# A change to a kernel

A Trainium2 kernel in raw Bass. Each change is traced through the code before it is run; then its result is given, and at the end why.

## The inputs

The reference program's inputs, by name, type and shape:

~~~text
x: float32 [16, 256, 128]
ctx_768: float32 [16, 64, 96]
mask_1x1xSxS2_bk0: bool [1, 1, 256, 64]
g_xattn: float32 [4]
g_ffn: float32 [4]
L0_xattn_Wq: float32 [128, 512]
L0_xattn_Wk: float32 [96, 512]
L0_xattn_Wv: float32 [96, 512]
L0_xattn_Wo: float32 [512, 128]
L0_xattn_bo: float32 [128]
L0_ffn_gate_w: float32 [8, 128]
L0_ffn_down_w: float32 [8, 64, 128]
L0_ffn_down_b: float32 [8, 64]
L0_ffn_up_w: float32 [8, 128, 64]
L0_ffn_up_b: float32 [8, 128]
L1_xattn_wq: float32 [128, 128]
L1_xattn_bq: float32 [128]
L1_xattn_wk: float32 [96, 128]
L1_xattn_bk: float32 [128]
L1_xattn_wv: float32 [96, 128]
L1_xattn_bv: float32 [128]
L1_xattn_wo: float32 [128, 128]
L1_xattn_bo: float32 [128]
L1_ffn_router_w: float32 [128, 8]
L1_ffn_router_b: float32 [8]
L1_ffn_we_gate: float32 [8, 128, 128]
L1_ffn_we_up: float32 [8, 128, 128]
L1_ffn_we_down: float32 [8, 128, 128]
L2_xattn_Wq: float32 [128, 1024]
L2_xattn_Wk: float32 [96, 1024]
L2_xattn_Wv: float32 [96, 1024]
L2_xattn_Wo: float32 [1024, 128]
L2_xattn_bo: float32 [128]
L2_ffn_gate_w: float32 [8, 128]
L2_ffn_gate_bias: float32 [8]
L2_ffn_w1: float32 [8, 128, 128]
L2_ffn_w3: float32 [8, 128, 128]
L2_ffn_w2: float32 [8, 128, 128]
L2_ffn_sw1: float32 [256, 128]
L2_ffn_sw3: float32 [256, 128]
L2_ffn_sw2: float32 [128, 256]
L3_xattn_ln_gamma: float32 [128]
L3_xattn_ln_beta: float32 [128]
L3_xattn_Wq: float32 [128, 1024]
L3_xattn_Wkv: float32 [96, 2048]
L3_xattn_Wo: float32 [1024, 128]
L3_xattn_bo: float32 [128]
L3_ffn_clip_x: float32 [1]
L3_ffn_clip_down: float32 [1]
L3_ffn_w_gate: float32 [352, 128]
L3_ffn_w_up: float32 [352, 128]
L3_ffn_w_down: float32 [128, 352]
~~~

## The kernel

This version passes the check below. Parts that the changes do not touch are left out, as marked.

~~~python
from contextlib import ExitStack
import concourse.bass as bass
from concourse import mybir
F32 = mybir.dt.float32
BF16 = mybir.dt.bfloat16
F32R = mybir.dt.float32r
U8 = mybir.dt.uint8
ALU = mybir.AluOpType
ACT = mybir.ActivationFunctionType
AX = mybir.AxisListType
ds = bass.ds
P = 128
BATCHES = 16
SEQ = 256
D = 128
KEYS = 64
DC = 96
TILES = BATCHES * SEQ // P
BANK = 512
# ... lines 20 to 25 left out
NEG = -1e30
BIG = 3e38
class Layer:
    def __init__(self, l, H, dh, K, before):
        self.l, self.H, self.dh, self.K, self.scale = l, H, dh, K, dh ** -0.5
        self.C = H // 2
        self.halves = H * KEYS // BANK
        self.wchunks = H * dh // P
        self.tile0 = TILES * l
        self.half0 = TILES * sum(b.halves for b in before)
        self.fill0 = BATCHES * sum(b.halves for b in before)
        self.small = dh < KEYS
# ... lines 38 to 43 stand in the diff
FIRST, LAST = -5, 36
OPENING = (-5, -4, -3)
OPENING_EXPERT = {0: -5, 2: -4, 4: -3}
class Signals:
# ... lines 48 to 53 stand in the diff
        self.f0_loaded = sem("f0_loaded")
        self.f1_loaded = sem("f1_loaded")
        self.f2_loaded = sem("f2_loaded")
        self.f3_loaded = sem("f3_loaded")
        self.consts_made = sem("consts_made")
        self.consts2 = sem("consts2")
        self.tg_made = sem("tg_made")
        self.ctxT_done = sem("ctxT_done")
        self.ctxT_evac = sem("ctxT_evac")
        self.ctx_ones = sem("ctx_ones")
# ... lines 64 to 69 stand in the diff
        self.kT_done = sem("kT_done")
        self.wq1_copied = sem("wq1_copied")
        self.q1_done = sem("q1_done")
        self.q1_evac = sem("q1_evac")
        self.kbd_made = sem("kbd_made")
        self.q_round = sem("q_round")
        self.bq_made = sem("bq_made")
        self.mask_made = sem("mask_made")
# ... lines 78 to 145 left out
        self.sig_exp = sem("sig_exp")
# ... lines 147 to 189 left out
def link(eng, sm, count):
    def step_done(ins):
        count[0] += 1
        ins.then_inc(sm, 1)
        eng.wait_ge(sm, count[0])
    return step_done
def flamingo_program(nc, io):
    with ExitStack() as ctx:
# ... lines 198 to 201 left out
        def sem(name):
            return ctx.enter_context(nc.semaphore(name))
        S = [ps("S0", [P, 1024]), ps("S1", [P, 1024])]
        PT = ps("PT", [P, 1024])
        GV = ps("GV", [P, BANK])
        OX = ps("OX", [P, BANK])
        halves = lambda t: (t[:, 0:BANK], t[:, BANK:2 * BANK])
        m_banks = [halves(PT), halves(S[0])]
        n_banks = [(GV[:, :], OX[:, :]), halves(S[1])]
# ... lines 211 to 221 left out
        ctx_in = arena[:, 8192:8192 + 8 * DC].rearrange("p (n d) -> p n d", n=8)
        wv_in = sb("wv_in", [P, 1024])
        wo_in = sb("wo_in", [P, 1024])
        hid3 = arena[:, :].rearrange("p (c t) -> p c t", c=3)
        wT = arena[:, 4096:4096 + 8 * 322].rearrange("p (c k) -> p c k", c=8)
        M = sb("M", [P, 16, D])
# ... lines 228 to 234 left out
        gates_in = sb("gates_in", [P, 8])
        tg = sb("tg", [P, 8])
        bo_in = sb("bo_in", [P, 4, D])
        add_row = sb("add_row", [P, D])
        ln_g = sb("ln_g", [P, 1])
        ln_b = sb("ln_b", [P, 1])
        bq_in = sb("bq_in", [P, 1])
        hmask = sb("hmask", [P, 16])
        bq_scaled = sb("bq_scaled", [P, 1])
        kvm = arena[:, 0:16 * (DC + 1)].rearrange("p (h k) -> p h k", h=16)
        kT = M[:, 0:8, :].rearrange("p h d -> p (h d)")
        wq1 = M[:, 8, :]
        qT = sb("qT", [P, 2, P])
        mask_in = sb("mask_in", [P, 2, KEYS], U8)
        mask_f = sb("mask_f", [P, 2, KEYS])
        mask_add = sb("mask_add", [P, 2, KEYS], BF16)
        mask_row = sb("mask_row", [P, 2])
# ... lines 252 to 268 left out
        gw_in = sb("gw_in", [8, 2, D])
# ... lines 270 to 273 left out
        router_b = sb("router_b", [P, 8])
        gbias = sb("gbias", [P, 8])
# ... lines 276 to 308 left out
        clip_in = sb("clip_in", [P, 2])
        sig = sb("sig", [P, 2])
# ... lines 311 to 327 left out
        stored = [s.out_stored0, s.out_stored1]
        ffn_tiles = {1: 8, 2: 10}
        k0 = {1: 0, 2: GROUPS * 8}
        x_tok = io["x"].rearrange("b (h p) d -> p (b h) d", p=P)
        out_tok = io["out"].rearrange("b (h p) d -> p (b h) d", p=P)
        block = ctx.enter_context(nc.Block())
        @block.sync
# ... lines 335 to 355 stand in the diff
                    sp.wait_ge(s.mn_done, a.mn0)
                if l == 2:
                    sp.wait_ge(s.wq1_copied, 1)
                w = a.H * a.dh
                nm = ["Wq", "Wk", "Wv", "Wo"] if l != 1 else ["wq", "wk", "wv", "wo"]
                sp.dma_start(wq_in[:, 0:w], io[f"L{l}_xattn_{nm[0]}"]).then_inc(s.attn_w_loaded, 16)
                if l == 3:
                    sp.dma_start(wk_in[0:DC, 0:w], io["L3_xattn_Wkv"][:, 0:w]).then_inc(s.attn_w_loaded, 16)
                    sp.dma_start(wv_in[0:DC, 0:w], io["L3_xattn_Wkv"][:, w:2 * w]).then_inc(s.attn_w_loaded, 16)
                else:
                    sp.dma_start(wk_in[0:DC, 0:w], io[f"L{l}_xattn_{nm[1]}"]).then_inc(s.attn_w_loaded, 16)
                    sp.dma_start(wv_in[0:DC, 0:w], io[f"L{l}_xattn_{nm[2]}"]).then_inc(s.attn_w_loaded, 16)
                sp.dma_start(wo_in[:, 0:w].rearrange("p (c n) -> p c n", n=D),
                             io[f"L{l}_xattn_{nm[3]}"].rearrange("(c p) n -> p c n", p=P)).then_inc(s.attn_w_loaded, 16)
# ... lines 370 to 378 stand in the diff
            load(upb_in[:, :], io["L0_ffn_up_b"], s.f0_loaded)
            load(db_in[:, :], io["L0_ffn_down_b"].rearrange("(j e) c -> j (e c)", e=2), s.f0_loaded)
            for n, w in enumerate(("we_gate", "we_up", "we_down")):
                load(moe1[:, n, :, :], io["L1_ffn_" + w].rearrange("e d f -> d e f"), s.f1_loaded)
            load(router_w[:, :], io["L1_ffn_router_w"], s.f1_loaded)
            for n, w in enumerate(("w1", "w3", "w2")):
                load(moe2_in[:, n, 0:8, :], io["L2_ffn_" + w].rearrange("e f d -> f e d"), s.f2_loaded)
            load(moe2_in[:, 0, 8:10, :], io["L2_ffn_sw1"].rearrange("(e f) d -> f e d", f=P), s.f2_loaded)
            load(moe2_in[:, 1, 8:10, :], io["L2_ffn_sw3"].rearrange("(e f) d -> f e d", f=P), s.f2_loaded)
            load(moe2_in[:, 2, 8:10, :], io["L2_ffn_sw2"].rearrange("d (e f) -> d e f", f=P), s.f2_loaded)
            for n, w in enumerate(("w_gate", "w_up")):
                load(q_in[:, n, 0:2, :], io["L3_ffn_" + w][0:256, :].rearrange("(c p) d -> p c d", p=P), s.f3_loaded)
                load(q_in[0:96, n, 2, :], io["L3_ffn_" + w][256:352, :], s.f3_loaded)
            load(q_in[:, 2, :, :].rearrange("p c i -> p (c i)")[:, 0:352], io["L3_ffn_w_down"], s.f3_loaded)
            for a in ATTN[1:]:
                attention_weights(a)
            for g in range(GROUPS):
                sp.wait_ge(s.y_done, g + 1)
                sp.dma_start(out_tok[:, 4 * g:4 * g + 4, :], x[:, 4 * g:4 * g + 4, :]).then_inc(stored[g % 2], 16)
            for n in range(2):
                sp.wait_ge(stored[n], 16 * (GROUPS // 2))
        W_LOADS = [64, 160, 224, 288]
        @block.gpsimd
        def _(pool):
# ... lines 403 to 421 left out
            def attention(a):
                steps_of_layer = sum(TILES * (1 if b.l != 3 else 6) for b in ATTN[:a.l])
                per = 6 if a.l == 3 else 1
                def step(t, r, i, between=None):
# ... lines 426 to 432 left out
                    if is_tile(n):
                        j = r
                        done(pool, s.mv_done, a.tile0 + n)
                        pool.tensor_tensor(rstd[:, j, 0:1], mv[:, j, 1:2], eps[:, :], ALU.add).then_inc(s.rstd_step, 1)
# ... lines 437 to 439 left out
                        else:
# ... lines 441 to 446 left out
                            pool.tensor_tensor(rstd[:, j, 3:4], rstd[:, j, 3:4], eps[:, :], ALU.add).then_inc(s.rstd_step, 1)
# ... lines 448 to 452 left out
                    if is_tile(n):
                        done(pool, s.mv2_done, a.tile0 + n)
                        pool.tensor_tensor(rstd2[:, q, 0:1], mv2[:, q, 1:2], eps[:, :], ALU.add).then_inc(s.rstd2_step, 1)
# ... lines 456 to 458 left out
                    if is_tile(n):
                        done(pool, s.zinv_done, a.tile0 + n)
                        pr = probs[:, (r + 1) % 4, 0:a.H * KEYS].rearrange("p (h k) -> p h k", h=a.H)
                        z = zinv[:, (r + 1) % 2, 0:a.H].unsqueeze(2).to_broadcast([P, a.H, KEYS])
# ... lines 463 to 479 left out
            def moe_splits(l):
                E, K0 = ffn_tiles[l], k0[l]
                pool.wait_ge(s.xnT_copied, TILES * l)
                for g in range(2):
                    split_tokens(l, g, slice(g, g + 1))
# ... lines 485 to 489 left out
            step = attention(ATTN[0])
# ... lines 491 to 501 left out
            for g in range(2):
                split_tokens(0, g, slice(g, g + 1))
            pool.wait_ge(s.g_done, ATTN[1].gfill0)
# ... lines 505 to 511 left out
            pool.wait_ge(s.m_evac, ATTN[2].mn0)
            pool.wait_ge(s.mn_done, ATTN[2].mn0)
            step = attention(ATTN[1])
# ... lines 515 to 517 left out
            qround = link(pool, s.q_round, [0])
            pool.wait_ge(s.q_step, Q3["inverses"])
            for n in range(9):
                m = n if n < 6 else 6
                w = q_in[:, n // 3, n % 3, :]
                qround(pool.tensor_scalar(w, w, q_inv[:, m:m + 1], MAGIC, ALU.mult, ALU.add))
            qa = q_in[:, :, :, :].rearrange("p a c d -> p (a c d)")
            qround(pool.tensor_scalar(qa, qa, -MAGIC, QMAX, ALU.add, ALU.min))
            qround(pool.tensor_scalar(qa, qa, -QMAX - 1.0, None, ALU.max))
            step = attention(ATTN[2])
# ... lines 528 to 530 left out
            step = attention(ATTN[3])
# ... lines 532 to 542 left out
            def add_y(g, r):
                done(pool, s.y_mul, g)
                pool.tensor_tensor(x[:, ds(4 * g, 4), :], y[:, r, :, :], x[:, ds(4 * g, 4), :], ALU.add).then_inc(s.y_done, 1)
            for r in range(2):
                add_y(r, r)
            with pool.Fori(1, 4) as i:
                for r in range(2):
# ... lines 550 to 561 stand in the diff
                    n = a.prep0 + c
                    act.wait_ge(s.wt_done, n + 1)
                    act.activation(wT[:, c, 0:P + 2 * K], wT_bank(c)[:, 0:P + 2 * K], ACT.Copy).then_inc(s.wt_evac, 1)
                if between:
                    between()
                if a.small:
                    for q in range(2):
# ... lines 569 to 579 stand in the diff
                        ins.then_inc(sm, 1)
            def attention(a):
                routed, rt0 = a.l in (1, 2), TILES * (a.l - 1)
                def step(t, r, i, between=None):
                    n = t + 1
                    if is_tile(n):
                        done(act, s.sub_done, a.tile0 + n)
                        pr = probs[:, (r + 1) % 4, 0:a.H * KEYS]
                        act.activation(pr, pr, ACT.Exp).then_inc(s.exp_done, 1)
                    n = t + 3
                    if is_tile(n):
# ... lines 591 to 595 left out
                        if a.l == 3:
                            act.activation(dst, OX[:, 0:P], ACT.Identity, scale=ln_g[:, :], bias=ln_b[:, :]).then_inc(s.xT_evac, 1)
# ... lines 598 to 608 left out
                    def filled(k):
                        if r % 2 == 1:
                            pair, kk = i + (r + 5) // 4, k + (a.halves if r == 1 else 0)
                            if a.small or not is_pair(pair):
# ... lines 613 to 635 left out
                    if a.small and is_tile(t + 3):
                        done(act, s.q1_done, t + 3)
                        done(act, s.scores_done, a.tile0 + t + 1)
                        act.activation(qT[:, (r + 3) % 2, :], GV[:, 0:P], ACT.Identity, scale=a.scale, bias=bq_scaled[:, :]).then_inc(s.q1_evac, 1)
                    if between:
                        between()
                    filled(a.halves - 1)
                    if routed and is_tile(t - 3):
# ... lines 644 to 650 stand in the diff
            for q in range(2):
                act.wait_ge(s.w0_done, q + 1)
                dst = w_high[:, UP0:UP0 + BANK] if q == 0 else w0[:, 4:8, :].rearrange("p j n -> p (j n)")
                act.activation(dst, S[0][:, BANK * q:BANK * q + BANK], ACT.Copy).then_inc(s.w0_evac, 1)
            act.wait_ge(s.gwT_done, 1)
            act.activation(gw_db[:, :], GV[:, 0:20], ACT.Copy).then_inc(s.gwT_evac, 1)
            act.wait_ge(s.f0_logits, 1)
            act.activation(lg[0:16, 0, :], OX[0:16, 0:8], ACT.Copy, scale=1.0 / SEQ).then_inc(s.f0_lg, 1)
            act.wait_ge(s.route_step, ROUTE["exp0_ready"])
            act.activation(ra[0:16, 0, :], lg[0:16, 1, :], ACT.Exp).then_inc(s.f0_exp, 1)
            prep(ATTN[1])
# ... lines 662 to 697 left out
            step1 = attention(ATTN[1])
            opening(step1)
            steps(act, step1)
            def second_exp():
                act.wait_ge(s.route_step, ROUTE["exp1_ready"])
                act.activation(r2[:, :], r1[:, :], ACT.Exp).then_inc(s.route_exp, 1)
            prep(ATTN[2], second_exp)
            step2 = attention(ATTN[2])
# ... lines 706 to 713 left out
            act.activation(ra[:, :, :], lg[:, :, :], ACT.Exp).then_inc(s.route_exp, 1)
            prep(ATTN[3])
            step3 = attention(ATTN[3])
# ... lines 717 to 724 left out
            def gate3(g):
                act.activation(xnT[:, ds(g * BANK, BANK)], xnT[:, ds(g * BANK, BANK)], ACT.Identity,
                               scale=sx[:, 1:2], bias=magic[:, :]).then_inc(s.x_scaled, 1)
# ... lines 728 to 734 left out
            def silu_of(g, c):
# ... lines 736 to 738 left out
                act.activation(silu3[:, c, :], src, ACT.Silu, scale=gscale[:, c:c + 1]).then_inc(s.silu3_done, 1)
# ... lines 740 to 756 left out
            def scale_h2(g):
                hv = hid3[:, 2, g * BANK:(g + 1) * BANK]
                act.activation(hv, hv, ACT.Identity, scale=sx[:, 3:4], bias=magic[:, :]).then_inc(s.h2_scaled, 1)
# ... lines 760 to 763 left out
                act.activation(hq[:, g % 2, :, :], hid3[:, :, g * BANK:(g + 1) * BANK], ACT.Identity, bias=neg_magic[:, :]).then_inc(s.hq_made, 1)
            act.wait_ge(s.q3_step, Q3["h_scale"])
            scale_h2(0)
            for g in range(GROUPS):
                if g + 1 < GROUPS:
                    scale_h2(g + 1)
                integers_h(g)
# ... lines 771 to 784 stand in the diff
                dve.tensor_scalar(add_row[:, :], bo_in[:, a.l, :], tg[:, a.l:a.l + 1], 1.0 / a.H, ALU.mult, ALU.mult).then_inc(s.add_row_made, 1)
                dve.wait_ge(s.add_row_made, 2 * a.l + 1)
                row = N[DC:DC + 1, 0:a.H, :]
                bias = add_row[DC:DC + 1, :].unsqueeze(1).to_broadcast([1, a.H, D])
                if a.small:
                    dve.wait_ge(s.n_evac, a.mn0 + a.H // 8)
                    dve.tensor_tensor(row, row, bias, ALU.add).then_inc(s.add_row_made, 1)
                else:
                    dve.tensor_copy(row, bias).then_inc(s.add_row_made, 1)
            def attention(a):
                H = a.H
                W = H * KEYS
                def tokens(n):
                    return x[:, ds(n, 1), :].rearrange("p a d -> p (a d)")
                def step(t, r, i, between=None):
                    if is_tile(t - 1):
                        T, xt = a.tile0 + t - 1, tokens(t - 1)
                        dve.wait_ge(s.out_done, T + 1)
                        if a.l == 3:
                            dve.scalar_tensor_tensor(out=xt, in0=OX[:, 2 * P:3 * P], scalar=mask_row[:, (r + 1) % 2:(r + 1) % 2 + 1], in1=xt,
                                                     op0=ALU.add, op1=ALU.add).then_inc(s.x_done, 1)
                        else:
                            dve.tensor_tensor(xt, OX[:, 2 * P:3 * P], xt, ALU.add).then_inc(s.x_done, 1)
# ... lines 808 to 817 left out
                    if a.l == 3 and is_tile(t - 3):
                        dve.wait_ge(s.xn2_done, a.tile0 + t - 2)
                        dve.tensor_reduce(amax_x[:, ds(t - 3, 1)], xn2[:, (r + 1) % 2, :], AX.X, ALU.max,
# ... lines 821 to 828 left out
                    if is_tile(n):
                        T, p, j = a.tile0 + n, r % 2, (r + 2) % 4
                        sc = S[p][:, 0:W].rearrange("p (h k) -> p h k", h=H)
                        dve.wait_ge(s.scores_done, T + 1)
                        dve.tensor_reduce(nmax[:, p, 0:H], sc, AX.X, ALU.max, negate=True).then_inc(s.max_done, 1)
# ... lines 834 to 837 left out
                    if is_tile(n):
                        dve.wait_ge(s.max_done, T + 1)
                        done(dve, s.turned, a.half0 + a.halves * (n - 4) + a.halves - 1)
                        dve.tensor_tensor(probs[:, j, 0:W].rearrange("p (h k) -> p h k", h=H), sc,
                                          nmax[:, p, 0:H].unsqueeze(2).to_broadcast([P, H, KEYS]), ALU.add).then_inc(s.sub_done, 1)
                    n = t + 1
                    if is_tile(n):
                        T, p, j = a.tile0 + n, (r + 1) % 2, (r + 1) % 4
                        dve.wait_ge(s.exp_done, T + 1)
                        dve.tensor_reduce(zsum[:, p, 0:H], probs[:, j, 0:W].rearrange("p (h k) -> p h k", h=H), AX.X,
                                          ALU.add).then_inc(s.sum_done, 1)
                        dve.wait_ge(s.sum_done, T + 1)
                        done(dve, s.probs_done, T - 2)
                        dve.reciprocal(zinv[:, p, 0:H], zsum[:, p, 0:H]).then_inc(s.zinv_done, 1)
# ... lines 852 to 862 left out
            route = link(dve, s.route_step, route_count)
            def top2(n, p, L, A, B, one, two, v1, v2, t1):
                bc = lambda v: v.unsqueeze(2).to_broadcast([p, n, 8])
                rv = rev[0:p, :].unsqueeze(1).to_broadcast([p, n, 8])
                route(dve.tensor_reduce(v1, L, AX.X, ALU.max))
                route(dve.tensor_tensor(A, L, bc(v1), ALU.is_equal))
                route(dve.tensor_tensor(A, A, rv, ALU.mult))
                route(dve.tensor_reduce(t1, A, AX.X, ALU.max))
                route(dve.tensor_tensor(one, A, bc(t1), ALU.is_equal))
                route(dve.scalar_tensor_tensor(out=B, in0=one, scalar=-BIG, in1=L, op0=ALU.mult, op1=ALU.add))
                route(dve.tensor_reduce(v2, B, AX.X, ALU.max))
                route(dve.tensor_tensor(A, B, bc(v2), ALU.is_equal))
                route(dve.tensor_tensor(A, A, rv, ALU.mult))
                route(dve.tensor_reduce(t1, A, AX.X, ALU.max))
# ... lines 877 to 886 stand in the diff
            at("pooled")
            dve.wait_ge(s.w0_evac, 1)
            dve.tensor_tensor(w_low[:, UP0:UP0 + BANK], S[0][:, 0:BANK], w_high[:, UP0:UP0 + BANK].bitcast(F32),
                              ALU.subtract).then_inc(s.w0_low, 1)
            dve.wait_ge(s.f0_lg, 1)
            L, E0, G0, Z0 = lg[0:16, 0:1, :], lg[0:16, 1:2, :], ra[0:16, 0:1, :], lg[0:16, 2:3, :]
            u = lambda v: v[0:16, 0:1]
            bc0 = lambda v: u(v).unsqueeze(2).to_broadcast([16, 1, 8])
            route(dve.tensor_reduce(u(m1), L, AX.X, ALU.max))
            route(dve.tensor_tensor(E0, L, bc0(m1), ALU.subtract))
            at("exp0_ready")
            a1 = ATTN[1]
            dve.tensor_scalar(bq_scaled[:, :], bq_in[:, :], a1.scale, None, ALU.mult).then_inc(s.bq_made, 1)
            dve.wait_ge(s.wt_evac, a1.prep0 + 1)
            dve.tensor_tensor(kvm[:, :, :], wT[:, 0, P + a1.K:P + 2 * a1.K].unsqueeze(1).to_broadcast([P, 16, a1.K]),
                              hmask[:, :].unsqueeze(2).to_broadcast([P, 16, a1.K]), ALU.mult).then_inc(s.kvm_made, 1)
            dve.wait_ge(s.f0_exp, 1)
            route(dve.tensor_reduce(u(r1), G0, AX.X, ALU.add))
# ... lines 905 to 907 left out
            route(dve.tensor_tensor(u(r1), u(m1), u(m2), ALU.add))
            route(dve.tensor_scalar(u(r1), u(r1), 1e-8, None, ALU.add))
            route(dve.reciprocal(u(r2), u(r1)))
            route(dve.tensor_tensor(oh1[0:16, 0:1, :], oh1[0:16, 0:1, :], oh2[0:16, 0:1, :], ALU.add))
            route(dve.tensor_tensor(Z0, Z0, oh1[0:16, 0:1, :], ALU.mult))
            route(dve.tensor_scalar(Z0, Z0, u(r2), tg[0:16, 4:5], ALU.mult, ALU.mult))
# ... lines 914 to 926 left out
            def add0(g, r):
                done(dve, s.down0_done, g)
                xg = x[:, ds(4 * g, 4), :].rearrange("p t d -> p (t d)")
                dve.tensor_tensor(xg, PT[:, BANK * r:BANK * r + BANK], xg, ALU.add).then_inc(s.x0_done, 1)
# ... lines 931 to 933 left out
            prep(ATTN[1])
            dve.wait_ge(s.f3_loaded, 80)
            dve.wait_ge(s.sig_exp, 1)
            q = link(dve, s.q_step, [0])
            q(dve.tensor_reduce(q_max[:, 0:6], q_in[:, 0:2, :, :].rearrange("p a c d -> p (a c) d"), AX.X, ALU.max, apply_absolute_value=True))
            q(dve.tensor_reduce(q_max[:, 6:7], q_in[:, 2, :, :].rearrange("p c d -> p (c d)"), AX.X, ALU.max, apply_absolute_value=True))
# ... lines 940 to 943 left out
            q(dve.tensor_scalar(row_d[:, :], ident[:, :], q_max[:, 6:7], tg[:, 7:8], ALU.mult, ALU.mult))
            q(dve.tensor_scalar(sig[:, :], sig[:, :], 1.0, None, ALU.add))
            q(dve.reciprocal(sig[:, :], sig[:, :]))
            q(dve.tensor_scalar(sig[:, :], sig[:, :], 1.0 / QMAX, None, ALU.mult))
# ... lines 948 to 952 left out
            step1 = attention(ATTN[1])
# ... lines 954 to 959 left out
            def moe(l, step):
# ... lines 961 to 966 left out
                def gather(k, g, e):
                    done(dve, s.down_done, k)
                    done(dve, s.acc_done, k - 1)
                    for q in range(4):
                        xt = x[:, ds(4 * g + q, 1), :].rearrange("p a d -> p (a d)")
                        ins = dve.scalar_tensor_tensor(
                            out=xt, in0=PT[:, BANK * (e % 2) + P * q:BANK * (e % 2) + P * q + P],
                            scalar=gate[:, ds(4 * g + q, 1), e:e + 1].rearrange("p a b -> p (a b)"), in1=xt,
                            op0=ALU.mult, op1=ALU.add)
# ... lines 976 to 997 left out
            route(dve.tensor_tensor(lg[:, :, :], lg[:, :, :],
                                    router_b[:, :].unsqueeze(1).to_broadcast([P, TILES, 8]), ALU.add))
# ... lines 1000 to 1003 left out
            route(dve.tensor_scalar(r1[:, :], r2[:, :], 1.0, None, ALU.add))
# ... lines 1005 to 1008 left out
            route(dve.tensor_tensor(ra[:, :, :], ra[:, :, :], rb[:, :, :], ALU.add))
            route(dve.tensor_scalar(gate[:, :, 0:8], ra[:, :, :], tg[:, 5:6], None, ALU.mult))
            prep(ATTN[2])
            step2 = attention(ATTN[2])
# ... lines 1013 to 1015 left out
            route(dve.tensor_reduce(m1[:, :], lg[:, :, :], AX.X, ALU.max))
# ... lines 1017 to 1023 left out
            route(dve.tensor_reduce(r1[:, :], ra[:, :, :], AX.X, ALU.add))
            route(dve.reciprocal(r2[:, :], r1[:, :]))
            route(dve.tensor_tensor(gate[:, :, 0:8], ra[:, :, :], bct(r2[:, :]), ALU.mult))
            route(dve.tensor_tensor(lg[:, :, :], gate[:, :, 0:8], gbias[:, :].unsqueeze(1).to_broadcast([P, TILES, 8]), ALU.add))
            top2(TILES, P, lg[:, :, :], ra[:, :, :], rb[:, :, :], oh1[:, :, :], oh2[:, :, :], m1[:, :], m2[:, :], r1[:, :])
            route(dve.tensor_tensor(oh1[:, :, :], oh1[:, :, :], oh2[:, :, :], ALU.add))
            route(dve.tensor_tensor(oh2[:, :, :], gate[:, :, 0:8], oh1[:, :, :], ALU.mult))
            route(dve.tensor_scalar(gate[:, :, 0:8], oh2[:, :, :], tg[:, 6:7], None, ALU.mult))
            route(dve.tensor_copy(gate[:, :, 8:10], tg[:, 6:7].unsqueeze(1).to_broadcast([P, TILES, 2])))
            prep(ATTN[3])
            step3 = attention(ATTN[3])
            moe(2, step3)
            steps(dve, step3)
            q3 = link(dve, s.q3_step, [0])
            dve.wait_ge(s.xT2_evac, 4 * TILES)
            dve.wait_ge(s.amax_x_done, TILES)
            dve.tensor_reduce(amax1[:, 0:1], amax_x[:, :], AX.X, ALU.max).then_inc(s.amax_done, 1)
            dve.wait_ge(s.gmax_done, 1)
            q3(dve.tensor_tensor(sx[:, 0:1], gmax[:, 0:1], sig[:, 0:1], ALU.mult))
# ... lines 1043 to 1054 left out
            def maximum(g):
                done(dve, s.h3_done, 3 * g + 2)
                dve.tensor_reduce(amax[:, ds(g, 1)], hid3[:, :, ds(g * BANK, BANK)], AX.XY, ALU.max, apply_absolute_value=True).then_inc(s.q3_step, 1)
# ... lines 1058 to 1068 left out
            dve.tensor_reduce(amax1[:, 1:2], amax[:, 0:GROUPS], AX.X, ALU.max).then_inc(s.amax_done, 1)
            dve.wait_ge(s.gmax_done, 2)
            q3 = link(dve, s.q3_step, [3 + GROUPS])
            q3(dve.tensor_tensor(sx[:, 2:3], gmax[:, 1:2], sig[:, 1:2], ALU.mult))
# ... lines 1073 to 1076 left out
            def scale_h(g):
                hv = hid3[:, 0:2, g * BANK:(g + 1) * BANK]
                dve.tensor_scalar(hv, hv, sx[:, 3:4], MAGIC, ALU.mult, ALU.add).then_inc(s.h_scaled, 1)
# ... lines 1080 to 1098 left out
        def _(pe):
            def mm(out, lhsT, rhs, start=True, stop=True):
                return pe.matmul(out, lhsT, rhs, start=start, stop=stop)
            pe.wait_ge(s.consts2, 4)
            pe.wait_ge(s.ctx_loaded, 16)
            for n in range(8):
                ins = pe.transpose(S[0][0:DC, P * n:P * n + P], ctx_in[:, n, :], ident[:, :])
                if n % 4 == 3:
                    ins.then_inc(s.ctxT_done, 1)
            def prep(a):
                K = a.K
                pe.wait_ge(s.attn_w_loaded, W_LOADS[a.l])
                if a.l == 0:
                    pe.wait_ge(s.ctxT_evac, 2)
                for c in range(a.wchunks):
                    if c >= 4:
                        pe.wait_ge(s.wt_evac, a.prep0 + c - 3)
                    if c == 2 and a.l == 3:
                        pe.wait_ge(s.w2_evac, 8)
                        pe.wait_ge(s.w2_low, 5)
                    o = wT_bank(c)
                    pe.transpose(o[:, 0:P], wq_in[:, c * P:c * P + P], ident[:, :])
                    pe.transpose(o[:, P:P + K], wk_in[0:K, c * P:c * P + P], ident[0:K, 0:K])
                    pe.transpose(o[:, P + K:P + 2 * K], wv_in[0:K, c * P:c * P + P], ident[0:K, 0:K]).then_inc(s.wt_done, 1)
                pe.wait_ge(s.wt_evac, a.prep0 + min(a.wchunks, 4))
                if a.small:
# ... lines 1125 to 1143 stand in the diff
                H, K = a.H, a.K
                routed, rt0 = a.l in (1, 2), TILES * (a.l - 1)
                def step(t, r, i, between=None):
                    n = t + 2
                    if is_tile(n):
                        T, p = a.tile0 + n, r % 2
                        gb = 2 * i + (r + 2) // 2
                        pe.wait_ge(s.xT_evac, T + 1)
                        done(pe, s.sub_done, T - 2)
                        if a.small:
# ... lines 1154 to 1159 left out
                        for k in range(a.halves):
                            o = S[p][:, BANK * k:BANK * k + BANK]
                            cols = slice(BANK * k, BANK * k + BANK)
                            if a.small:
                                ins = mm(o, qT[:, p, :], G[:, ((r + 2) // 2) % 2, cols])
                            else:
                                ins = mm(o, xT[:, p, :], G[:, gs, cols].rearrange("p a c -> p (a c)"), stop=a.l != 3)
                            if a.l == 3:
                                ins = mm(o.rearrange("p (h k) -> p h k", h=8), ident_bf[:, :],
                                         mask_add[:, p, :].unsqueeze(1).to_broadcast([P, 8, KEYS]), start=False)
# ... lines 1170 to 1180 left out
                    if routed and is_tile(t - 4):
# ... lines 1182 to 1184 left out
                        mm(OX[:, 3 * P:3 * P + 8], xn2T[:, r % 2, :], router_w[:, :] if a.l == 1 else gwT[:, 1, :]).then_inc(s.router_done, 1)
# ... lines 1186 to 1191 left out
                    def fill(k):
                        if r % 2 == 1:
                            pair, kk = i + (r + 5) // 4, k + (a.halves if r == 1 else 0)
                            if a.small or not is_pair(pair):
# ... lines 1196 to 1204 left out
                            for h in range(4):
                                ins = mm(GV[:, P * h:P * h + P], M[0:K, 4 * kk + h, :], ctxT[0:K, ds(pair * P, P)])
                            ins.then_inc(s.g_done, 1)
                        else:
# ... lines 1209 to 1212 left out
                            if k == 0:
                                pe.wait_ge(s.ctx_b_done, BATCHES * a.l + b + 1)
                                m = b + 1 if not isinstance(b, int) else min(b + 1, BATCHES - 1)
                                if a.small:
# ... lines 1217 to 1219 left out
                            else:
                                done(pe, s.v_evac, a.fill0 + a.halves * b + k - 1)
                                if a.small:
                                    pe.wait_ge(s.q1_evac, t + 4)
                            rhs = N[0:DC + 1, 8 * k:8 * k + 8, :].rearrange("p (c e) d -> p e c d", e=2)
                            for e in range(2):
                                ins = mm(GV[64 * e:64 * e + 64, :].rearrange("p (c d) -> p c d", d=D), ctx_b[0:DC + 1, par, :], rhs[:, e, :, :])
# ... lines 1227 to 1236 left out
                    def output():
# ... lines 1238 to 1245 left out
                        for c in range(a.C):
                            if c % 4 == 0:
                                done(pe, s.turned_evac, a.half0 + a.halves * t + c // 4)
                            ins = mm(OX[:, 2 * P:3 * P], pT[:, r % 2, P * c:P * c + P], V[:, (r // 2) % 2, P * c:P * c + P],
# ... lines 1250 to 1255 left out
                    if a.small and is_tile(t + 3):
# ... lines 1257 to 1261 left out
                        mm(GV[:, 0:P], wq1, xT[:, (r + 3) % 2, :]).then_inc(s.q1_done, 1)
                    if between:
                        between()
                    if not a.small:
                        fill(a.halves - 1)
                    if is_tile(t):
                        output()
# ... lines 1269 to 1280 stand in the diff
            for q in range(2):
                for j in range(4):
                    src = down_in[:, j, :] if q == 0 else up_in[:, j, :]
                    ins = pe.transpose(S[0][:, BANK * q + P * j:BANK * q + P * j + P], src, ident[:, :])
                ins.then_inc(s.w0_done, 1)
            for n in range(2):
                ins = pe.transpose(GV[:, 8 * n:8 * n + 8], gw_in[:, n, :], ident[0:8, 0:8])
# ... lines 1288 to 1290 left out
            mm(OX[0:16, 0:8], pooled[:, :], gwT[:, 0, :]).then_inc(s.f0_logits, 1)
# ... lines 1292 to 1294 left out
            prep(ATTN[1])
# ... lines 1296 to 1299 left out
            for j in range(4):
                ins = mm(GV[:, 16 * j:16 * j + 16], sel_e[:, j, :], w0T[:, :])
            ins.then_inc(s.f0_cols, 1)
            def up0(g, r):
                pe.wait_ge(s.x_split, 2 * g + 2)
                for j in range(4):
                    done(pe, s.act0_done, 4 * (g - 1) + j)
                    o = S[j // 2][:, BANK * (j % 2):BANK * (j % 2) + BANK]
                    cols = slice(UP0 + P * j, UP0 + P * j + P)
                    mm(o, w_low[:, cols], xh[:, r, :], stop=False)
                    mm(o, w_high[:, cols], xl[:, r, :], start=False, stop=False)
                    mm(o, w_high[:, cols], xh[:, r, :], start=False).then_inc(s.up0_done, 1)
            def down0(g, r):
                done(pe, s.gated0_done, 4 * g + 3)
                done(pe, s.x0_done, g - 2)
                for q in range(4):
                    o = PT[:, BANK * r + P * q:BANK * r + P * q + P]
                    for j in range(4):
                        mm(o, h0[:, r, j, P * q:P * q + P], w0[:, 4 + j, :], start=(j == 0), stop=False)
                    ins = mm(o, ones[0:8, :], w0bias[:, ds(2 * g + q // 2, 1), :].rearrange("p a d -> p (a d)"), start=False)
# ... lines 1320 to 1335 left out
            step1 = attention(ATTN[1])
            opening(step1)
            pe.wait_ge(s.x0_done, GROUPS)
            def moe(l, step, down_w):
                E, K0 = ffn_tiles[l], k0[l]
                def gate_up(k, g, e):
                    if e == 0:
                        pe.wait_ge(s.x_split, 2 * GROUPS * l + 2 * g + 2)
                    par = slice(g % 2, g % 2 + 1) if isinstance(g, int) else ds(g % 2, 1)
                    high, low = (v[:, par, :].rearrange("p a t -> p (a t)") for v in (xh, xl))
                    for n, sm in enumerate((s.silu_done, s.hid_done)):
                        done(pe, sm, k - 2)
                        cols = slice(P * (E * n + e), P * (E * n + e) + P)
                        o = S[n][:, BANK * (e % 2):BANK * (e % 2) + BANK]
                        mm(o, w_low[:, cols], high, stop=False)
                        mm(o, w_high[:, cols], low, start=False, stop=False)
                        ins = mm(o, w_high[:, cols], high, start=False)
                    ins.then_inc(s.gu_done, 1)
                def down(k, e):
                    done(pe, s.hid_done, k)
                    done(pe, s.acc_done, k - 2)
                    for q in range(4):
                        o = BANK * (e % 2) + P * q
                        ins = mm(PT[:, o:o + P], hid[:, e % 2, P * q:P * q + P], down_w[:, e, :])
# ... lines 1360 to 1383 left out
            prep(ATTN[2])
            step2 = attention(ATTN[2])
# ... lines 1386 to 1399 left out
            prep(ATTN[3])
            step3 = attention(ATTN[3])
# ... lines 1402 to 1413 left out
            mm(GV[:, 0:D], ones[:, :], row_d[:, :]).then_inc(s.q3_rs, 1)
            pe.wait_ge(s.q_evac, 4)
            def gate_up3(g):
                done(pe, s.xq_made, g)
                rhs = xq[:, ds(g, 1), :].rearrange("p a t -> p (a t)")
                for c in range(3):
                    done(pe, s.silu3_done, 3 * (g - 1) + c)
                    mm(S[0][:, BANK * c:BANK * c + BANK] if c < 2 else PT[:, 0:BANK], wq3[:, 0, c, :], rhs)
                    done(pe, s.h3_done, 3 * (g - 1) + c)
                    mm(S[1][:, BANK * c:BANK * c + BANK] if c < 2 else PT[:, BANK:2 * BANK], wq3[:, 1, c, :], rhs).then_inc(s.gu3_done, 1)
# ... lines 1424 to 1426 left out
            def down3(g, r):
# ... lines 1428 to 1430 left out
                for q in range(4):
                    for c in range(3):
                        ins = mm(PT[:, BANK * r + P * q:BANK * r + P * q + P], hq[:, r, c, P * q:P * q + P], wq3[:, 2, c, :],
                                 start=(c == 0), stop=(c == 2))
                ins.then_inc(s.down3_done, 1)
            pe.wait_ge(s.h3_done, 3 * GROUPS)
            down3(0, 0)
            down3(1, 1)
# ... lines 1439 to 1445 stand in the diff
        "L0_xattn_Wq", "L0_xattn_Wk", "L0_xattn_Wv", "L0_xattn_Wo", "L0_xattn_bo",
        "L0_ffn_gate_w", "L0_ffn_down_w", "L0_ffn_down_b", "L0_ffn_up_w", "L0_ffn_up_b",
        "L1_xattn_wq", "L1_xattn_bq", "L1_xattn_wk", "L1_xattn_bk", "L1_xattn_wv", "L1_xattn_bv",
        "L1_xattn_wo", "L1_xattn_bo",
        "L1_ffn_router_w", "L1_ffn_router_b", "L1_ffn_we_gate", "L1_ffn_we_up", "L1_ffn_we_down",
        "L2_xattn_Wq", "L2_xattn_Wk", "L2_xattn_Wv", "L2_xattn_Wo", "L2_xattn_bo",
        "L2_ffn_gate_w", "L2_ffn_gate_bias", "L2_ffn_w1", "L2_ffn_w3", "L2_ffn_w2", "L2_ffn_sw1", "L2_ffn_sw3",
        "L2_ffn_sw2",
        "L3_xattn_ln_gamma", "L3_xattn_ln_beta", "L3_xattn_Wq", "L3_xattn_Wkv", "L3_xattn_Wo", "L3_xattn_bo",
        "L3_ffn_clip_x", "L3_ffn_clip_down", "L3_ffn_w_gate", "L3_ffn_w_up", "L3_ffn_w_down"]
def kernel(**inputs):
# ... lines 1457 to 1460 left out
    arrays, io = {}, {}
    for name in _INS:
        a = np.ascontiguousarray(inputs[name])
        arrays[f"in_{name}"] = a
        io[name] = nc.dram_tensor(f"in_{name}", a.shape, mybir.dt.from_np(a.dtype), kind="ExternalInput").ap()
    io["out"] = nc.dram_tensor("out", (BATCHES, SEQ, D), F32, kind="ExternalOutput").ap()
# ... lines 1467 to 1469 left out
~~~

## The check

Each version is built for the chip and then run in the instruction-level simulator with its race detector on. The run must end, and the outputs must be finite and agree with the reference within bounds. A version can fail by a data race, a semaphore race, a deadlock, NaN or inf, wrong values, a read of memory that it has not written, or a refusal by the build. The simulator fills memory that was never written with NaN and refuses most reads of bytes that still belong to an earlier tile.

## Change 1, to the kernel above

~~~diff
--- before.py
+++ after.py
@@ -38,6 +38,7 @@
         self.gfill0 = BATCHES * sum(b.halves for b in before if not b.small)
         self.prep0 = sum(b.wchunks for b in before)
         self.mn0 = sum(b.H // 8 for b in before)
+        self.md0 = sum(b.H // 8 for b in before if not b.small)
 ATTN = []
 for _l, (_heads, _dh, _rows) in enumerate([(8, 64, DC), (16, 8, DC + 1), (16, 64, DC), (16, 64, DC)]):
     ATTN.append(Layer(_l, _heads, _dh, _rows, ATTN[:]))
@@ -48,6 +49,8 @@
     def __init__(self, sem):
         self.x_loaded = sem("x_loaded")
         self.small_loaded = sem("small_loaded")
+        self.gates_loaded = sem("gates_loaded")
+        self.x0_loaded = sem("x0_loaded")
         self.mask_loaded = sem("mask_loaded")
         self.ctx_loaded = sem("ctx_loaded")
         self.attn_w_loaded = sem("attn_w_loaded")
@@ -64,6 +67,7 @@
         self.wt_done = sem("wt_done")
         self.wt_evac = sem("wt_evac")
         self.mn_done = sem("mn_done")
+        self.m_done = sem("m_done")
         self.m_evac = sem("m_evac")
         self.n_evac = sem("n_evac")
         self.kvm_made = sem("kvm_made")
@@ -335,21 +339,6 @@
         def _(sp):
             def load(dst, src, sm):
                 sp.dma_start(dst, src).then_inc(sm, 16)
-            sp.dma_start(ctx_in[:, :, :], io["ctx_768"].rearrange("b k d -> (b k) d").rearrange("(n p) d -> p n d", p=P)).then_inc(s.ctx_loaded, 16)
-            load(gates_in[:, 0:4], io["g_xattn"].partition_broadcast(P), s.small_loaded)
-            load(gates_in[:, 4:8], io["g_ffn"].partition_broadcast(P), s.small_loaded)
-            for l in range(4):
-                load(bo_in[:, l, :], io[f"L{l}_xattn_bo"].partition_broadcast(P), s.small_loaded)
-            load(ln_g[:, :], io["L3_xattn_ln_gamma"].rearrange("(p a) -> p a", a=1), s.small_loaded)
-            load(ln_b[:, :], io["L3_xattn_ln_beta"].rearrange("(p a) -> p a", a=1), s.small_loaded)
-            load(bq_in[:, :], io["L1_xattn_bq"].rearrange("(p a) -> p a", a=1), s.small_loaded)
-            load(router_b[:, :], io["L1_ffn_router_b"].partition_broadcast(P), s.small_loaded)
-            load(gbias[:, :], io["L2_ffn_gate_bias"].partition_broadcast(P), s.small_loaded)
-            load(clip_in[:, 0:1], io["L3_ffn_clip_x"].partition_broadcast(P), s.small_loaded)
-            load(clip_in[:, 1:2], io["L3_ffn_clip_down"].partition_broadcast(P), s.small_loaded)
-            load(gw_in[:, 0, :], io["L0_ffn_gate_w"], s.small_loaded)
-            load(gw_in[:, 1, :], io["L2_ffn_gate_w"], s.small_loaded)
-            load(mask_in[:, :, :], io["mask_1x1xSxS2_bk0"].rearrange("a b (h p) k -> p (a b h) k", p=P), s.small_loaded)
             def attention_weights(a):
                 l = a.l
                 if l:
@@ -370,9 +359,25 @@
                 if l == 1:
                     sp.dma_start(wk_in[DC:DC + 1, 0:P], io["L1_xattn_bk"].rearrange("(a n) -> a n", a=1)).then_inc(s.attn_w_loaded, 16)
                     sp.dma_start(wv_in[DC:DC + 1, 0:P], io["L1_xattn_bv"].rearrange("(a n) -> a n", a=1)).then_inc(s.attn_w_loaded, 16)
+            sp.dma_start(ctx_in[:, :, :], io["ctx_768"].rearrange("b k d -> (b k) d").rearrange("(n p) d -> p n d", p=P)).then_inc(s.ctx_loaded, 16)
             attention_weights(ATTN[0])
+            load(gates_in[:, 0:4], io["g_xattn"].partition_broadcast(P), s.gates_loaded)
+            load(gates_in[:, 4:8], io["g_ffn"].partition_broadcast(P), s.gates_loaded)
+            load(clip_in[:, 0:1], io["L3_ffn_clip_x"].partition_broadcast(P), s.gates_loaded)
+            load(clip_in[:, 1:2], io["L3_ffn_clip_down"].partition_broadcast(P), s.gates_loaded)
+            load(bo_in[:, 0, :], io["L0_xattn_bo"].partition_broadcast(P), s.gates_loaded)
             for q in range(4):
-                sp.dma_start(x[:, 8 * q:8 * q + 8, :], x_tok[:, 8 * q:8 * q + 8, :]).then_inc(s.x_loaded, 16)
+                load(x[:, 8 * q:8 * q + 8, :], x_tok[:, 8 * q:8 * q + 8, :], s.x_loaded if q else s.x0_loaded)
+            for l in range(1, 4):
+                load(bo_in[:, l, :], io[f"L{l}_xattn_bo"].partition_broadcast(P), s.small_loaded)
+            load(ln_g[:, :], io["L3_xattn_ln_gamma"].rearrange("(p a) -> p a", a=1), s.small_loaded)
+            load(ln_b[:, :], io["L3_xattn_ln_beta"].rearrange("(p a) -> p a", a=1), s.small_loaded)
+            load(bq_in[:, :], io["L1_xattn_bq"].rearrange("(p a) -> p a", a=1), s.small_loaded)
+            load(router_b[:, :], io["L1_ffn_router_b"].partition_broadcast(P), s.small_loaded)
+            load(gbias[:, :], io["L2_ffn_gate_bias"].partition_broadcast(P), s.small_loaded)
+            load(gw_in[:, 0, :], io["L0_ffn_gate_w"], s.small_loaded)
+            load(gw_in[:, 1, :], io["L2_ffn_gate_w"], s.small_loaded)
+            load(mask_in[:, :, :], io["mask_1x1xSxS2_bk0"].rearrange("a b (h p) k -> p (a b h) k", p=P), s.small_loaded)
             sp.wait_ge(s.consts2, 4)
             load(down_in[:, :, :], io["L0_ffn_down_w"].rearrange("(j e) c d -> (e c) j d", e=2), s.f0_loaded)
             load(up_in[:, :, :].rearrange("p j (e c) -> p (j e) c", e=2), io["L0_ffn_up_w"].rearrange("e d c -> d e c"), s.f0_loaded)
@@ -550,12 +555,14 @@
                     add_y(2 * i + r, r)
         @block.scalar
         def _(act):
-            act.wait_ge(s.small_loaded, SMALL)
-            act.activation(tg[:, :], gates_in[:, :], ACT.Tanh).then_inc(s.tg_made, 1)
-            act.activation(sig[:, :], clip_in[:, :], ACT.Exp, scale=-1.0).then_inc(s.sig_exp, 1)
             for q in range(2):
                 act.wait_ge(s.ctxT_done, q + 1)
                 act.activation(ctxT[0:DC, BANK * q:BANK * q + BANK], S[0][0:DC, BANK * q:BANK * q + BANK], ACT.Copy).then_inc(s.ctxT_evac, 1)
+            def gates():
+                act.wait_ge(s.gates_loaded, GATES)
+                act.activation(tg[:, :], gates_in[:, :], ACT.Tanh).then_inc(s.tg_made, 1)
+                act.activation(sig[:, :], clip_in[:, :], ACT.Exp, scale=-1.0).then_inc(s.sig_exp, 1)
+                act.wait_ge(s.tg_made, 1)
             def prep(a, between=None):
                 K = a.K
                 for c in range(a.wchunks):
@@ -569,11 +576,11 @@
                         act.wait_ge(s.kT_done, q + 1)
                         act.activation(kT[:, BANK * q:BANK * q + BANK], S[0][:, BANK * q:BANK * q + BANK], ACT.Copy).then_inc(s.m_evac, 1)
                 for q in range(a.H // 8):
-                    act.wait_ge(s.mn_done, a.mn0 + q + 1)
                     for out, banks, sm, func, scale in ((M, m_banks[q], s.m_evac, ACT.Copy, a.scale),
                                                         (N, n_banks[q], s.n_evac, ACT.Identity, tg[0:K, a.l:a.l + 1])):
                         if out is M and a.small:
                             continue
+                        act.wait_ge(s.m_done if out is M else s.mn_done, (a.md0 if out is M else a.mn0) + q + 1)
                         by_parity = out[0:K, 8 * q:8 * q + 8, :].rearrange("p (c e) d -> p e c d", e=2)
                         for e in range(2):
                             ins = act.activation(by_parity[:, e, :, :], banks[e][0:K, :].rearrange("p (c d) -> p c d", d=D), func, scale=scale)
@@ -644,7 +651,7 @@
                         act.wait_ge(s.xT2_evac, a.tile0 + t - 2)
                         act.activation(xnT[:, ds((t - 3) * P, P)], xn2T[:, (r + 1) % 2, :], ACT.Copy).then_inc(s.xnT_copied, 1)
                 return step
-            prep(ATTN[0])
+            prep(ATTN[0], gates)
             step = attention(ATTN[0])
             opening(step)
             steps(act, step)
@@ -771,14 +778,6 @@
         @block.vector
         def _(dve):
             dve.memset(ctxT[DC:P, :], 1.0).then_inc(s.ctx_ones, 1)
-            dve.wait_ge(s.small_loaded, SMALL)
-            dve.wait_ge(s.tg_made, 1)
-            mstep = link(dve, s.mask_made, [0])
-            mstep(dve.tensor_copy(mask_f[:, :, :], mask_in[:, :, :]))
-            mstep(dve.tensor_reduce(mask_row[:, :], mask_f[:, :, :], AX.X, ALU.max))
-            mstep(dve.tensor_scalar(mask_add[:, :, :], mask_f[:, :, :], -1.0, -NEG, ALU.add, ALU.mult))
-            mstep(dve.tensor_scalar(mask_row[:, :], mask_row[:, :], -1.0, BIG, ALU.add, ALU.mult))
-            mstep(dve.tensor_scalar(mask_row[:, :], mask_row[:, :], BIG, 0.0, ALU.mult, ALU.mult))
             def prep(a):
                 if a.l:
                     dve.wait_ge(s.add_row_made, 2 * a.l)
@@ -877,10 +876,20 @@
                 route(dve.tensor_tensor(two, A, bc(t1), ALU.is_equal))
             def at(name):
                 assert ROUTE[name] == route_count[0], (name, route_count[0])
-            dve.wait_ge(s.x_loaded, 64)
+            dve.wait_ge(s.gates_loaded, GATES)
+            dve.wait_ge(s.tg_made, 1)
             prep(ATTN[0])
             step = attention(ATTN[0])
+            dve.wait_ge(s.x0_loaded, 16)
             opening(step)
+            dve.wait_ge(s.small_loaded, SMALL)
+            mstep = link(dve, s.mask_made, [0])
+            mstep(dve.tensor_copy(mask_f[:, :, :], mask_in[:, :, :]))
+            mstep(dve.tensor_reduce(mask_row[:, :], mask_f[:, :, :], AX.X, ALU.max))
+            mstep(dve.tensor_scalar(mask_add[:, :, :], mask_f[:, :, :], -1.0, -NEG, ALU.add, ALU.mult))
+            mstep(dve.tensor_scalar(mask_row[:, :], mask_row[:, :], -1.0, BIG, ALU.add, ALU.mult))
+            mstep(dve.tensor_scalar(mask_row[:, :], mask_row[:, :], BIG, 0.0, ALU.mult, ALU.mult))
+            dve.wait_ge(s.x_loaded, 48)
             steps(dve, step)
             dve.wait_ge(s.xT2_evac, TILES)
             route(dve.tensor_reduce(pooled[:, :], token_sum[:, :].rearrange("p (b t) -> p b t", b=BATCHES), AX.X, ALU.add))
@@ -1125,19 +1134,22 @@
                     for q in range(2):
                         mm(S[0][:, BANK * q:BANK * q + BANK], wk_in[0:K, 0:P], ctxT[0:K, BANK * q:BANK * q + BANK]).then_inc(s.kT_done, 1)
                     pe.wait_ge(s.kvm_made, 1)
-                for h in range(a.H):
-                    q, cols = h // 8, slice(P * (h // 2 % 4), P * (h // 2 % 4) + P)
-                    if h == 8:
+                for q in range(a.H // 8):
+                    heads = [(h, slice(P * (h // 2 % 4), P * (h // 2 % 4) + P), slice(64 * (h % 2), 64 * (h % 2) + 64))
+                             for h in range(8 * q, 8 * q + 8)]
+                    if q == 1:
                         pe.wait_ge(s.wt_evac, a.prep0 + a.wchunks)
-                    if a.small:
-                        ins = mm(n_banks[q][h % 2][0:K, cols], kvm[:, h, :], wo_in[:, 0:P])
-                    else:
-                        c, p0 = h // 2, 64 * (h % 2)
-                        rows = slice(p0, p0 + 64)
-                        mm(m_banks[q][h % 2][0:K, cols], wT[rows, c, P:P + K], wT[rows, c, 0:P])
-                        ins = mm(n_banks[q][h % 2][0:K, cols], wT[rows, c, P + K:P + 2 * K], wo_in[rows, c * P:c * P + P])
-                    if h % 8 == 7:
-                        ins.then_inc(s.mn_done, 1)
+                    if not a.small:
+                        for h, cols, rows in heads:
+                            ins = mm(m_banks[q][h % 2][0:K, cols], wT[rows, h // 2, P:P + K], wT[rows, h // 2, 0:P])
+                        ins.then_inc(s.m_done, 1)
+                    for h, cols, rows in heads:
+                        if a.small:
+                            ins = mm(n_banks[q][h % 2][0:K, cols], kvm[:, h, :], wo_in[:, 0:P])
+                        else:
+                            c = h // 2
+                            ins = mm(n_banks[q][h % 2][0:K, cols], wT[rows, c, P + K:P + 2 * K], wo_in[rows, c * P:c * P + P])
+                    ins.then_inc(s.mn_done, 1)
                 pe.wait_ge(s.m_evac, a.mn0 + a.H // 8)
                 pe.wait_ge(s.n_evac, a.mn0 + a.H // 8)
             def attention(a):
@@ -1269,12 +1281,12 @@
                     if a.small:
                         fill(1)
                 return step
-            pe.wait_ge(s.mask_made, 5)
             prep(ATTN[0])
             pe.wait_ge(s.add_row_made, 2)
             step = attention(ATTN[0])
             opening(step)
             steps(pe, step)
+            pe.wait_ge(s.mask_made, 5)
             pe.wait_ge(s.xT2_evac, TILES)
             pe.wait_ge(s.f0_loaded, 64)
             pe.wait_ge(s.small_loaded, SMALL)
@@ -1439,7 +1451,8 @@
             with pe.Fori(1, 4) as i:
                 for r in range(2):
                     down3(2 * i + r, r)
-SMALL = 16 * 16
+GATES = 5 * 16
+SMALL = 11 * 16
 ROUTE = {"pooled": 1, "exp0_ready": 3, "gates0": 23, "exp1_ready": 36, "exp2_ready": 45}
 Q3 = {"inverses": 6, "weights": 10, "x_scale": 3, "h_scale": 3 + GROUPS + 2}
 _INS = ["x", "ctx_768", "mask_1x1xSxS2_bk0", "g_xattn", "g_ffn",
~~~

### Trace

1. The hunks, in diff order.
- `Layer.md0`: new count, the sum of H//8 over earlier non-small layers.
- `Signals`: new semaphores `gates_loaded`, `x0_loaded`, `m_done`.
- SP: `ctx_in` first, then layer 0 weights, five loads on `gates_loaded`, `x` in four quarters (the first on `x0_loaded`), then the remaining small loads.
- ACT start: Tanh to `tg` and Exp to `sig` move into `gates()`, after the `ctxT` copies. The ACT wait on `small_loaded` goes.
- ACT prep: M copies wait on `m_done`, N copies on `mn_done`. `prep(ATTN[0], gates)`.
- DVE: the mask chain moves from the start to after `opening(step)`. New waits on `gates_loaded`, `x0_loaded` and `small_loaded`; `x_loaded` becomes 48.
- PE prep: eight M matmuls, then eight N matmuls, per group q.
- PE: `mask_made` wait moves from before `prep(ATTN[0])` to after layer 0's steps.
- Constants: GATES = 80, SMALL = 176.

2. DMA counts. On `gates_loaded`: `gates_in` twice, `clip_in` twice, `bo_in[:, 0, :]` once, so 5*16 = 80 = GATES. On `small_loaded`: `bo_in` for l = 1..3 (3), `ln_g`, `ln_b`, `bq_in`, `router_b`, `gbias` (5), `gw_in` (2), `mask_in` (1), so 11*16 = 176 = SMALL. The old sixteen loads are 5+11, so none is lost. For `x`, q = 0 goes to `x0_loaded` (16) and q = 1..3 to `x_loaded` (48). The Trainium skill's DMA page warns that a partial count says nothing about which DMA landed. Each printed wait takes the full total of its semaphore, and nothing printed increments these later, so no wait can be met by a different mix. This is why a split x semaphore was needed for an early start, and it is there.

3. SP blocking. `attention_weights(ATTN[0])` has l = 0, so the `if l:` waits do not apply; it is called after its definition. Its four loads give 64 = `W_LOADS[0]`. The first wait on SP after that is `sp.wait_ge(s.consts2, 4)`, which now follows all new loads, so no moved load can be held up by it. Any other waiter on `x_loaded` would stand in left-out lines.

4. Who reads `x` before 48? DVE does `dve.wait_ge(s.x0_loaded, 16)` and then `opening(step)`. OPENING is (-5, -4, -3), FIRST = -5. The lines of the statistics are left out; with a first trip at -5 their offset can be at most t + 5 for tile 0 to start there, giving tiles 0, 1, 2. Quarter 0 holds tiles 0..7. The add into `x` uses t - 1, negative here. Tile 8 would come at t = 3, inside `steps`, which follows `dve.wait_ge(s.x_loaded, 48)`. Pool takes tile n after `mv_done`, so it stays behind DVE. The last tile, 31, is in quarter 3 and comes after 48 too.

5. `tg` and `sig`. Writer: ACT Tanh in `gates()`, after `gates_loaded` reaches 80, so `gates_in` and `clip_in` are complete. First ACT reader: the N copy with `scale=tg[0:K, 0:1]`. Formerly the PE wait on `mask_made` stood between them, through DVE's `tg_made` wait and then `mn_done`. That chain is gone. Does ACT read a stale scale? `act.wait_ge(s.tg_made, 1)` is the last line of `gates()`, and `between()` runs before the q loop. Closed on the same engine. DVE waits for `gates_loaded` and `tg_made` before `prep(ATTN[0])`, which reads `bo_in[:, 0, :]` and `tg[:, 0:1]`; both are covered. `sig` is read by DVE after `sig_exp`.

6. Removed ACT wait on `small_loaded`. ACT reads `ln_g` and `ln_b` in layer 3. Is that read ordered with their DMA? PE waits `small_loaded` >= SMALL before the transposes that raise `w0_done`, and ACT waits `w0_done` before layer 1. So DMA -> PE -> ACT is a chain well before layer 3. `bq_scaled` is DVE's, written after DVE's own wait on SMALL; PE then waits `kvm_made`, a later DVE increment, and ACT takes `mn_done` from PE. In case DVE's two writes might overlap, the write of `bq_scaled` carries `bq_made`; its waiter is not printed, and this part is untouched.

7. Other small operands. `bo_in[:, 1..3, :]`, `router_b`, `gbias`: DVE reads them after layer 0, behind `dve.wait_ge(s.small_loaded, SMALL)`. `gw_in`: PE reads it after its own SMALL wait. `mask_in`: the first mstep is behind SMALL. The mask chain uses `link`, so each step waits for the previous one, as the vector page requires for a same-engine read-after-write. `mask_add` is first read by PE in layer 3, and the moved wait `mask_made` >= 5 stands after layer 0. `mask_row` is read by DVE only for a.l == 3.

8. Deadlock through the moved waits. DVE order: gates, prep(0), opening, SMALL, mask, x 48, steps. In the opening, `t + 2` and `t + 1` are at most -1, so DVE's waits for scores and exp do not run. Its prep(0) needs only `tg_made`. `tg_made` needs ACT past four `wt_done`, which PE raises after `consts2`, `ctx_loaded`, `attn_w_loaded` and `ctxT_evac`. PE reaches these without anything from DVE's mask. PE then waits `add_row_made` 2 from DVE prep(0), which needs only ACT and DMA. No cycle. Afterwards PE waits `mask_made`, which DVE raised before its own steps.

9. `m_done` counts. PE raises it once per q in non-small layers: layer 0 gives 1; layer 2 gives 2, 3; layer 3 gives 4, 5. ACT waits md0 + q + 1. md0 is 0 for layer 0, 1 for layer 2 and 3 for layer 3: waits 1; 2, 3; 4, 5. They match. Layer 1 skips M by `continue` before the wait. `mn_done` is raised once per q after the N loop: 1; 2, 3; 4, 5; 6, 7, against mn0 = 0, 1, 3, 5. Equal to before, so the SP and Pool waits on it still count right.

10. Bank conflict once ACT may read M while PE writes N. q = 0: ACT reads PT; PE writes GV and OX, then in layers 2 and 3 S[0] for M of q = 1. q = 1: ACT reads S[0]; PE writes S[1]. N copies of q = 0 read GV and OX while PE is in S[0] and S[1]. All are different banks. Does the `m_done` increment on h = 7 cover h = 0..6? The TensorE page states that matmuls complete in program order, across row tiles too, so it does.

11. Row tiles. Even heads use rows 0..63 and bank index 0; odd heads use rows 64..127 and bank index 1. The page on PSUM warns that two row tiles must not write one bank at once. `m_banks[q][h % 2]` keeps each row tile to its own bank within M, and N likewise. At the M to N boundary h = 7 writes PT's second half and h = 0 writes GV. Closed. The matmuls all have start and stop true on disjoint columns, so the bit clearing loses no sum.

12. Operands and early overwrite. For q = 0, chunks 0..3 are read after `wt_evac` of min(wchunks, 4); for q = 1, chunks 4..7 after the full count, whose wait is now under `if q == 1`. For layer 1, `rows` is computed and unused. Middle case, layer 2: ACT writes M[0:96, 0:8] at `m_done` 2, over the old `kT`. Pool read `kT` in layer 1 for `kbd_made`, which PE waited for before these matmuls, so `m_done` covers it; `wq1` at M[:, 8] is covered by `m_done` 3. ACT's copies into N still come only after `mn_done`. PE leaves prep only after both evac totals.

13. No fault was found in the printed lines. The riskiest new access is ACT's N copy reading `tg` without the old mask chain; `act.wait_ge(s.tg_made, 1)` closes it. Next is the earlier M copy, closed by `m_done` and by banks distinct from GV, OX and S[1]. The remaining doubt lies in left-out waits that might have leaned on the old early `mask_made`, `small_loaded` or `x_loaded` order. The forecast is a pass.

Verdict before the run: it passes the check (chance of passing: 86 in 100).

### Result

The version passed the check.

## Why change 1 passed

A near version failed with a data race:

~~~text
RaceCondition: Single-core race (core 0)
READ(tg) without proper synchronization with prior op WRITE(tg) which is Activation instruction #7, but this READ is only synchronized with Activation instructions through #6.
Prior Instruction I-1554 : ACT Activation wait:S[gates_loaded]>=80 out=[dt.float32@tg_set:[[8, 128], [1, 8]]] in=[dt.float32@gates_in_set:[[8, 128], [1, 8]], 0, 1, 0] func=ActivationFunctionType.Tanh  update:S[tg_made]++1
Current Instruction I-1559 : ACT Activation out=[dt.float32@N_set:[[2048, 96], [256, 4], [1, 128]]] in=[dt.float32@GV_set:[[512, 96], [1, 512]], 0, dt.float32@tg_set:[[8, 96], [1, 1]], 0] func=ActivationFunctionType.Identity 
~~~

From that version to this one (the hunks that bear on the fault; 4 others are left out):

~~~diff
--- before.py
+++ after.py
@@ -561,4 +563,5 @@
                 act.activation(tg[:, :], gates_in[:, :], ACT.Tanh).then_inc(s.tg_made, 1)
                 act.activation(sig[:, :], clip_in[:, :], ACT.Exp, scale=-1.0).then_inc(s.sig_exp, 1)
+                act.wait_ge(s.tg_made, 1)
             def prep(a, between=None):
                 K = a.K
~~~

The easiest place to break was layer 0's N copy on ACT. It takes `tg[0:K, a.l:a.l + 1]` as its scale, and the same engine has just written `tg` in `gates()`.

Before the change, other engines ordered that pair. DVE waited for `tg_made` before the mask chain, PE waited for `mask_made` 5 before `prep(ATTN[0])`, and ACT waited for PE's `mn_done`. Moving both the mask chain and the PE wait after the opening or later removed that path.

The near version shows the gap. I-1554 is the Tanh that writes `tg` and raises `tg_made`; I-1559 is the Identity activation from GV to N that reads `tg`. The message calls the read synchronized only through Activation #6, while the write is #7. This version adds `act.wait_ge(s.tg_made, 1)` as the last line of `gates()`, which runs as `between()` ahead of the copies.

The rule, from the message, is that issue order on ACT alone does not order a read after a write. The vector page measures a stale ScalarE case, an accumulator output used as the next op's `scale`.

The `m_done` split is the other new risk. Its values 1; 2, 3; 4, 5 equal the waits from md0 = 0, 1, 3, and the M banks (PT, S[0]) differ from the N banks written meanwhile (GV and OX, S[1]).

The trace in hindsight. The forecast was right. Step 5 decided it: it named the lost path through the mask chain and the `tg_made` wait that replaces it, the exact pair of the near version's message. Recounted: GATES 80, SMALL 176, x 16 + 48, and `m_done` 1; 2, 3; 4, 5.

Step 4's statistics offset, step 12's claim about reads of `kT`, and the unprinted waiter for `bq_made` in step 6 rested on left-out lines. The pass settles, for the simulator, the doubt in step 13 about left-out waits relying on the old order. The chip was not run.

To carry over. When a wait or a block on another engine is moved later, check whether it also ordered a write and a later read on one and the same ACT queue; if it did and nothing else orders the pair, that engine needs a wait that covers the write, or an explicit drain, before the read.
